# A change to a kernel

A Trainium2 kernel in Tile. Each change is traced through the code before it is run; then its result is given, and at the end why.

## The inputs

From the reference program:

~~~python
kernel_name = 'mk_cond_resid_d4_seqx_r4_9c0c0f'
~~~

The reference program's inputs, by name, type and shape:

~~~text
x: float32 [32, 64, 512]
itok_B_1_198: int32 [32]
itok_B_0_3: int32 [32]
itok_B_0_6: int32 [32]
itok_Bx257_0_4111: int32 [32, 257]
itok_B_37_3939: int32 [32]
L0_cond_weights: float32 [200, 64, 64]
L1_cond_W_base: float32 [512, 512]
L1_cond_Wt: float32 [512, 512]
L1_cond_A: float32 [4, 16, 512]
L1_cond_B_w: float32 [4, 512, 16]
L1_cond_Wp: float32 [512, 512]
L1_cond_scaling: float32 [4]
L2_cond_W: float32 [512, 512]
L2_cond_A: float32 [8, 16, 512]
L2_cond_Bm: float32 [8, 512, 16]
L2_cond_scalings: float32 [8]
L3_cond_Wq: float32 [512, 512]
L3_cond_Wk: float32 [256, 512]
L3_cond_Wv: float32 [256, 512]
L3_cond_Wo: float32 [512, 512]
L3_cond_q_norm_scale: float32 [64]
L3_cond_k_norm_scale: float32 [64]
L3_cond_k_blocks: float32 [4112, 4, 16, 64]
L3_cond_v_blocks: float32 [4112, 4, 16, 64]
~~~

## The kernel

This version passes the check below. Parts that the changes do not touch are left out, as marked.

~~~python
from contextlib import ExitStack
import concourse.bass as bass
import concourse.tile as tile
from concourse import mybir
from concourse._compat import with_exitstack
from concourse.masks import make_identity
F32 = mybir.dt.float32
I32 = mybir.dt.int32
AF = mybir.ActivationFunctionType
ALU = mybir.AluOpType
AX = mybir.AxisListType
PSUM = bass.MemoryType.PSUM
DRAM = bass.MemoryType.DRAM
B, T, D = 32, 64, 512
P = 128
NT = B * T // P
NC = D // P
H, G, HD = 8, 4, 64
BLOCK, NBLK, WINDOW = 16, 257, 256
WBLK = 21
WPOS = WBLK * BLOCK
KC = WPOS // 3
ENT = 5
E1, R1, E2, R2 = 4, 16, 8, 16
KV1, KVB = 3, 8
SCALE = 256.0**-0.5
EPS = 1e-6
# ... lines 28 to 33 left out
def cond_resid_kernel(
# ... lines 35 to 53 left out
    wqT: bass.AP,
    wkvT: bass.AP,
    woT: bass.AP,
    qns: bass.AP,
    kns: bass.AP,
    cache: bass.AP,
    invf: bass.AP,
    out: bass.AP,
):
    nc = tc.nc
    ctx.enter_context(
# ... lines 65 to 69 left out
    first.enter_context(
        tc.manual_schedule(engines={mybir.EngineType.DVE, mybir.EngineType.Activation})
    )
    const = ctx.enter_context(tc.tile_pool(name="const", bufs=1))
    wts = ctx.enter_context(tc.tile_pool(name="wts", bufs=1))
    keep = ctx.enter_context(tc.tile_pool(name="keep", bufs=1))
    dram = ctx.enter_context(tc.tile_pool(name="dram", bufs=1, space=DRAM))
    phase = ExitStack()
    lin = phase.enter_context(tc.tile_pool(name="lin", bufs=1))
# ... lines 79 to 84 stand in the diff
    def bank(name):
# ... lines 86 to 92 stand in the diff
    w0g = [lin.tile([P, PER, HD], F32, name=f"w0g{n}") for n in range(NG)]
    wds = [lin.tile([P, PER, P], F32, name=f"wd{n}") for n in range(2)]
    wq_s = wts.tile([P, NC, D], F32, name="wq_s")
    wkv_s = wts.tile([P, NC, D], F32, tag="kvo", name="wkv_s")
    prep_stack = ExitStack()
    prep = prep_stack.enter_context(tc.tile_pool(name="prep", bufs=1))
    NF = HD // 2
    ang = prep.tile([P, NT, NF], F32, name="ang")
    turns = prep.tile([P, NT * NF], F32, name="turns")
    red = prep.tile([P, NT * NF], F32, name="red")
    wbT_s = prep.tile([P, NC, D], F32, name="wbT_s")
    wb_s = prep.tile([P, NC, D], F32, name="wb_s")
    w2_s = prep.tile([P, NC, D], F32, name="w2_s")
    a2_s = prep.tile([P, NC, P], F32, name="a2_s")
    a1_s = prep.tile([P, NC, 2, N1], F32, name="a1_s")
    wt_s = prep.tile([P, NC, D], F32, name="wt_s")
# ... lines 109 to 115 stand in the diff
    def load_x(i):
        x0s[i] = xs.tile([P, D], F32, tag="x0", name=f"x0_{i}", bufs=6)
        nc.sync.dma_start(x0s[i], x[i * P : (i + 1) * P, :])
    part_i = const.tile([P, 1], I32, name="part_i")
    nc.gpsimd.iota(part_i, [[0, 1]], base=0, channel_multiplier=1)
    def part(op, by, name):
        ti = const.tile([P, 1], I32, name=name + "_i")
        nc.vector.tensor_scalar(ti, part_i, by, None, op0=op)
        tf = const.tile([P, 1], F32, name=name)
        nc.vector.tensor_copy(tf, ti)
        return tf
    t_p = part(ALU.bitwise_and, T - 1, "t_p")
# ... lines 128 to 144 stand in the diff
    adapters = []
    for name, idx, scal, ne in (("m_l1", idx1, scal1, E1), ("m_l2", idx2, scal2, E2)):
        ii = prep.tile([P, B], I32, name=name + "_i")
        nc.sync.dma_start(ii, idx.partition_broadcast(P))
        sb = prep.tile([P, ne], F32, name=name + "_s")
        nc.sync.dma_start(sb, scal.partition_broadcast(P))
        adapters.append((name, ne, ii, sb))
    for i in range(4):
        load_x(i)
    ident = const.tile([P, P], F32, name="ident")
    make_identity(nc, ident)
    for wd in wds:
# ... lines 157 to 166 stand in the diff
    def product_T(f, w, name):
        pt = bank(name)
# ... lines 169 to 179 stand in the diff
    for ic in range(NC):
        for k in range(NC):
            nc.tensor.transpose(
                turned_w[k][:, ic * P : (ic + 1) * P], wbT_s[:, ic, k * P : (k + 1) * P], ident
            )
    for k in range(NC):
# ... lines 186 to 197 stand in the diff
    for h in range(2):
        rows = slice(h * T, (h + 1) * T)
        mine = cond_f.rearrange("p (i h) -> p h i", h=2)[rows, h, :]
        nc.vector.tensor_scalar(
            wrow[rows, :], mine, float(T), t_p[rows, :], op0=ALU.mult, op1=ALU.add
        )
    def gather_w0(j):
        for n in range(PER):
            i = j * PER + n
            nc.gpsimd.indirect_dma_start(
                out=w0g[j][:, n, :],
                out_offset=None,
# ... lines 210 to 245 stand in the diff
        nc.vector.tensor_scalar(p1, p1, 4, None, op0=ALU.arith_shift_right)
        ws = const.tile([n, ki.shape[1]], F32, name=name + "_ws")
        nc.vector.tensor_scalar(ws, p1, -float(BLOCK), 0.0, op0=ALU.add, op1=ALU.max)
        nc.vector.tensor_scalar(ws, ws, float(NBLK - WBLK), None, op0=ALU.min)
        s0i = const.tile([n, ki.shape[1]], I32, name=name + "_s0i")
        nc.vector.tensor_scalar(s0i, ki, 4, None, op0=ALU.arith_shift_right)
# ... lines 252 to 272 stand in the diff
            want[:, w : w + 1],
            tab_f,
            op0=ALU.is_equal,
# ... lines 276 to 281 stand in the diff
    b_sel = {}
    m2T = prep.tile([P, D], F32, name="m2T")
    c12T = prep.tile([P, P], F32, name="c12T")
# ... lines 285 to 292 stand in the diff
                lhsT=wb_s[:, k, ic * P : (ic + 1) * P],
                rhs=w2_s[:, k, :],
                start=k == 0,
                stop=k == NC - 1,
# ... lines 297 to 302 stand in the diff
            for k in range(NC):
                nc.tensor.matmul(
                    pt[:, ic * n : (ic + 1) * n],
                    lhsT=w[:, k, ic * P : (ic + 1) * P],
                    rhs=f[:, k, :],
                    start=k == 0,
# ... lines 309 to 342 stand in the diff
    nc.vector.tensor_scalar(
        at_i, part_i, 4, E1 - 1, op0=ALU.logical_shift_right, op1=ALU.bitwise_and
    )
    e1_p = const.tile([P, 1], F32, name="e1_p")
    nc.vector.tensor_copy(e1_p, at_i)
    masks, index_f = [], []
    for (name, ne, ii, sb), ep in zip(adapters, (e1_p, e_p)):
        fi = prep.tile([P, B], F32, name=name + "_f")
        nc.vector.tensor_copy(fi, ii)
        index_f.append(fi)
        sx = prep.tile([P, ne], F32, name=name + "_x")
        sp = prep.tile([P, 1], F32, name=name + "_p")
        nc.vector.scalar_tensor_tensor(
# ... lines 356 to 359 left out
            op0=ALU.is_equal,
            op1=ALU.mult,
            accum_out=sp,
        )
        m = prep.tile([P, B], F32, name=name)
        nc.vector.tensor_scalar(m, fi, ep, sp, op0=ALU.is_equal, op1=ALU.mult)
        masks.append(m)
    pick1 = prep.tile([P, B, R1], F32, name="pick1")
    pick2 = prep.tile([P, B, R1], F32, name="pick2")
    for pick, m, n in ((pick2, masks[1], P), (pick1, masks[0], N1)):
        nc.vector.tensor_tensor(
            pick[:n],
            m[:n, :].unsqueeze(2).to_broadcast([n, B, R1]),
# ... lines 373 to 414 stand in the diff
        pos.unsqueeze(2).to_broadcast([P, NT, NF]),
        iv.unsqueeze(1).to_broadcast([P, NT, NF]),
        op=ALU.mult,
    )
    angf = ang.rearrange("p i f -> p (i f)")
    def turns_of(quarter):
        nc.vector.tensor_scalar(turns, angf, 1.0 / TWO_PI, quarter, op0=ALU.mult, op1=ALU.add)
        nc.vector.tensor_scalar(turns, turns, ROUND, None, op0=ALU.add)
        nc.vector.tensor_scalar(turns, turns, -ROUND, None, op0=ALU.add)
    def within_half(quarter):
        last = angf
        for part_of in (PI_1, PI_2, PI_3):
            nc.vector.scalar_tensor_tensor(
                red, turns, -part_of, last, op0=ALU.mult, op1=ALU.add
            )
            last = red
# ... lines 431 to 462 stand in the diff
        for c in chunks:
            nc.tensor.matmul(
                picked[c, 1],
                lhsT=m2T[:, c * P : (c + 1) * P],
                rhs=pick2.rearrange("p b r -> p (b r)"),
# ... lines 468 to 470 left out
        for c in chunks:
            for n in range(2):
                rows = slice(n * N1, (n + 1) * N1)
                nc.tensor.matmul(
                    picked[c, n],
                    lhsT=m1T[rows, c * P : (c + 1) * P],
                    rhs=pick1[rows].rearrange("p b r -> p (b r)"),
                    start=n == 0,
                    stop=True,
                )
# ... lines 481 to 486 stand in the diff
    )
    l_p = const.tile([P, 1], F32, name="l_p")
    nc.vector.tensor_copy(l_p, l_i)
    mine_e = const.tile([P, B], F32, name="mine_e")
    nc.vector.tensor_scalar(index_f[1], index_f[1], float(E1), None, op0=ALU.add)
    nc.vector.tensor_tensor(mine_e, index_f[1], index_f[0], op=ALU.subtract)
    nc.vector.scalar_tensor_tensor(
        mine_e, mine_e, l_p, index_f[0], op0=ALU.mult, op1=ALU.add
    )
    brow = const.tile([P, SETS], I32, name="brow")
    for q in range(Q):
        rows = slice(q * 2 * R1, (q + 1) * 2 * R1)
        nc.vector.tensor_scalar(
            brow[rows, :],
            mine_e.rearrange("p (s q) -> p q s", q=Q)[rows, q, :],
            float(R1),
            off_p[rows, :],
            op0=ALU.mult,
            op1=ALU.add,
        )
    own = const.tile([P, Q], F32, name="own")
    nc.vector.tensor_scalar(own, io_e[:, :Q], q_p, None, op0=ALU.is_equal)
    zs = {}
    def gather_ranked(j):
        b_sel[j] = xs.tile([P, 2, D], F32, tag="b_sel", name=f"b_sel_{j}")
        for n in range(2 * j, 2 * j + 2):
            nc.gpsimd.indirect_dma_start(
                out=b_sel[j][:, n % 2, :],
                out_offset=None,
                in_=ranked,
                in_offset=bass.IndirectOffsetOnAxis(ap=brow[:, n : n + 1], axis=0),
            )
    HT = GT // 2
# ... lines 520 to 541 stand in the diff
        zs[j] = z
    def layers12(j):
        into = x3p.tile([P, NC, GT], F32, name=f"x3T_{j}")
        pls = [bank(f"x3_{j}_{o}") for o in range(NC)]
        for o, pl in enumerate(pls):
            for c in range(NC):
                nc.tensor.matmul(
                    pl,
                    lhsT=mm_s[:, c, o * P : (o + 1) * P],
                    rhs=xTs[j][:, c, :],
# ... lines 552 to 554 left out
        for o, pl in enumerate(pls):
            for n in range(2):
                to = slice(n * HT, (n + 1) * HT)
                nc.tensor.matmul(
                    pl[:, to],
                    lhsT=b_sel[j][:, n, o * P : (o + 1) * P],
                    rhs=zs[j][:, to],
# ... lines 562 to 564 left out
            nc.scalar.copy(into[:, o, :], pl)
        xTs[j] = into
    for i in range(6, 10):
        load_x(i)
    layer0(1)
# ... lines 570 to 576 stand in the diff
    for n, (src, factor) in enumerate(((qns, -SCALE), (kns, 1.0))):
        g = prep.tile([P, HD], F32, name=f"g{n}")
        nc.sync.dma_start(g, src.partition_broadcast(P))
        nc.vector.tensor_scalar(g, g, 1.0, factor * HD**0.5, op0=ALU.add, op1=ALU.mult)
# ... lines 581 to 586 stand in the diff
    nc.vector.tensor_scalar(ent_t, ent_t, off_p[:KC, :], None, op0=ALU.add)
    lim = const.tile([KC, B], F32, name="lim")
    nc.vector.tensor_scalar(
        lim, kv_f[:KC, :], -1.0, float(NBLK * BLOCK), op0=ALU.mult, op1=ALU.add
    )
    nc.vector.tensor_scalar(lim, lim, float(T), None, op0=ALU.min)
    ent_ok = prep.tile([KC, B, ENT], F32, name="ent_ok")
    nc.vector.tensor_tensor(
        ent_ok, ent_t, lim.unsqueeze(2).to_broadcast([KC, B, ENT]), op=ALU.is_lt
    )
    tf = ent_t.rearrange("p b j -> p (b j)")
    of = ent_ok.rearrange("p b j -> p (b j)")
    nc.vector.scalar_tensor_tensor(of, tf, 0.0, of, op0=ALU.is_ge, op1=ALU.mult)
# ... lines 600 to 612 stand in the diff
    work_stack = ExitStack()
    work = far_side(work_stack, "work", 2)
    NOWN = 3 * B // NT
    def find_owners(i):
        m = work.tile([KC, NOWN, B * ENT], F32, tag="m", name=f"m_{i}", bufs=1)
        for n in range(NOWN):
            at = i * NOWN + n
            nc.vector.scalar_tensor_tensor(
                m[:, n, :],
                ent_blk,
                blk[:, at : at + 1],
                ent_tok,
                op0=ALU.is_equal,
                op1=ALU.mult,
            )
        nc.vector.tensor_reduce(owner[:, i * NOWN : (i + 1) * NOWN], m, axis=AX.X, op=ALU.max)
    tabs = {}
    def tables(j):
        for n in (1, 0):
            for i in range(j * PER, (j + 1) * PER):
                tabs[i, n] = qw.tile([P, 2, 2, NF], F32, tag=f"t{n}", name=f"t{n}_{i}", bufs=8)
                nc.vector.tensor_tensor(
                    tabs[i, n],
                    gains[:, n],
                    trig[:, :, i, :].unsqueeze(2).to_broadcast([P, 2, 2, NF]),
# ... lines 638 to 644 stand in the diff
        for part_of in turning(*args):
            part_of()
    def turning(pool, src, nh, tab, dst, name):
        a = dst.rearrange("p (h d) -> p h d", d=HD)
        s3 = src.rearrange("p (h d) -> p h d", d=HD)
        r = pool.tile([P, nh, HD], F32, tag=f"rb{nh}", name=name, bufs=1)
        def cosines():
            nc.vector.tensor_tensor(
                a,
                s3,
                tab[:, 0].rearrange("p s f -> p (s f)").unsqueeze(1).to_broadcast([P, nh, HD]),
                op=ALU.mult,
            )
        def sines():
            for s in range(2):
                to = slice(s * NF, (s + 1) * NF)
                of = slice((1 - s) * NF, (2 - s) * NF)
                nc.vector.tensor_tensor(
                    r[:, :, to],
                    s3[:, :, of],
                    tab[:, 1, s, :].unsqueeze(1).to_broadcast([P, nh, NF]),
                    op=ALU.mult,
                )
        def both_of():
            nc.vector.tensor_tensor(a, a, r, op=ALU.add)
        return cosines, sines, both_of
# ... lines 671 to 682 left out
    def keys_values(i, ssum):
# ... lines 684 to 691 left out
        nc.scalar.copy(nk[:, GW:], pkv[:, GW:])
        turned_by(work, pkv[:, :GW], G, tabs[i, 1], nk[:, :GW], f"kb_{i}")
    def put_keys(i):
        nc.sync.dma_start(newkv[i * P : (i + 1) * P, :], nks[i])
    def raw_queries(i, pq):
        for c in range(NC):
            nc.tensor.matmul(
                pq, lhsT=tokens(i, c), rhs=wq_s[:, c, :], start=c == 0, stop=c == NC - 1
            )
        qr = qrs[i] = qw.tile([P, D], F32, tag="qr", name=f"qr_{i}", bufs=4)
        nc.scalar.activation(qr, pq, AF.Square)
    def queries(i, pq, ssum):
        raw_queries(i, pq)
        sums(qrs[i], ssum)
        turned_by(qw, pq, H, tabs[i, 0], qrs[i], f"qb_{i}")
    def sums_of(i, n, name):
        return qw.tile([P, n], F32, tag=f"ss{n}", name=f"{name}_{i}", bufs=3)
    def turn_queries(i, pt):
        pt = pt.rearrange("p (c t) -> p c t", c=NC)
        for c in range(NC):
            nc.tensor.transpose(pt[:, c, :], qrs[i][:, c * P : (c + 1) * P], ident)
        qTs[i] = keepq.tile([P, 2, 2, 2, T], F32, tag="qT", name=f"qT_{i}", bufs=NT - PER)
        for gp in range(2):
            nc.scalar.copy(
# ... lines 716 to 741 stand in the diff
        ss = sums_of(i, G + H, "ss")
        keys_values(i, ss[:, :G])
        queries(i, bank(f"pq_{i}"), ss[:, G:])
        if i - 2 in qrs and i - 2 not in qTs:
            turn_back(i - 2)
        rooted(ss)
        scaled(nks[i][:, :GW], ss[:, :G], G)
        scaled(qrs[i], ss[:, G:], H)
        gather_some(stores)
# ... lines 751 to 772 stand in the diff
    both(1, 1)
    both(2, 1)
    both(3, 2)
# ... lines 776 to 800 stand in the diff
    def pool_of(name, bufs, **more):
        return ctx.enter_context(tc.tile_pool(name=name, bufs=bufs, reuse_waits="tile", **more))
    kvp2 = pool_of("kvp2", KVB - KV1)
    def load_old(b):
        pool = kvp if b % KVB < KV1 else kvp2
# ... lines 806 to 813 stand in the diff
        if i == 11:
            turn_back(9)
        if i == 12:
            turn_back(10)
# ... lines 818 to 825 stand in the diff
    def new_rows(b):
        rows = [new_row[:, c * B + b : c * B + b + 1] for c in range(3)]
        if b < KVB:
            now = const.tile([KC, 3], I32, name=f"now_{b}")
            nc.vector.tensor_copy(now, new_row.rearrange("k (c b) -> k b c", c=3)[:, b, :])
            rows = [now[:, c : c + 1] for c in range(3)]
        for c in range(3):
            nc.gpsimd.indirect_dma_start(
                out=kvts[b][:, c, :],
                out_offset=None,
                in_=newkv,
                in_offset=bass.IndirectOffsetOnAxis(ap=rows[c], axis=0),
                bounds_check=B * T - 1,
                oob_is_err=False,
            )
    def last_queries(i, pq):
        ss = sums_of(i, H, "qss")
        queries(i, pq, ss)
        rooted(ss)
        scaled(qrs[i], ss, H)
    last_queries(11, bank("pq_11"))
    new_rows(0)
    last_queries(12, bank("pq_12"))
# ... lines 849 to 855 left out
    att = pool_of("att", 2)
    ps_s = pool_of("ps_s", 3, space=PSUM)
    ps_t = pool_of("ps_t", 3, space=PSUM)
    ps_v = pool_of("ps_v", 1, space=PSUM)
    ps_f = pool_of("ps_f", 1, space=PSUM)
# ... lines 861 to 863 left out
        nc.scalar.activation(far, dist, AF.Square, bias=ncent[:, b : b + 1])
# ... lines 865 to 873 left out
        pk = ps_t.tile([P, 512], F32, tag="tr", name=f"pk_{b}_{gp}")
# ... lines 875 to 881 left out
    def scores_of(b, gp):
        pss, both = [], []
        tot = att.tile([P, 2], F32, tag="tot", name=f"tot_{b}_{gp}", bufs=4)
        for g2 in range(2):
            rows = slice(g2 * HD, (g2 + 1) * HD)
# ... lines 887 to 921 left out
            pp = ps_t.tile([P, 512], F32, tag="tr", name=f"pp_{b}_{gp}_{g2}")
# ... lines 923 to 949 left out
    def project(i):
# ... lines 951 to 968 left out
        y = att.tile([P, D], F32, tag="y", name=f"y_{i}", bufs=2)
        nc.scalar.copy(y, pf)
# ... lines 971 to 974 left out
    for n in range(-5, N + 3):
        if n == 8:
            first.close()
        if 0 <= n + 10 < N and steps[n + 10][1] == 0 and steps[n + 10][0] >= KV1:
            new_rows(steps[n + 10][0])
        if 0 <= n + 5 < N:
# ... lines 981 to 987 stand in the diff
            values_of(*steps[n - 1], pTs.pop(n - 1))
        if n % 4 == 1 and 0 <= (n - 5) // 4 < NT:
            project((n - 5) // 4)
        if 0 <= n + 2 < N:
            ss[n + 2] = finish(*ss[n + 2])
# ... lines 993 to 997 left out
            mask_in(steps[n + 4][0])
        if n == -5:
            last_queries(14, ps_v.tile([P, D], F32, tag="o", name="pq_14"))
            nc.scalar.activation(seen, seen, AF.Exp)
# ... lines 1002 to 1016 stand in the diff
    def flat(v, *shape):
        return np.ascontiguousarray(v).reshape(shape)
    wq = a["L3_cond_Wq"].reshape(2, 2, 2, HD, D).transpose(0, 2, 1, 3, 4).reshape(D, D)
    wo = a["L3_cond_Wo"].reshape(D, 2, 2, 2, HD).transpose(1, 3, 2, 4, 0)
    cache = np.stack([a["L3_cond_k_blocks"], a["L3_cond_v_blocks"]], axis=2)
    return {
        "x": flat(a["x"], B * T, D),
        "cond": a["itok_B_1_198"],
        "idx1": a["itok_B_0_3"],
        "idx2": a["itok_B_0_6"],
        "table": a["itok_Bx257_0_4111"],
        "kvlen": a["itok_B_37_3939"],
        "w0": flat(a["L0_cond_weights"], -1, HD),
        "wbT": flat(a["L1_cond_W_base"].T, D, D),
        "wt": a["L1_cond_Wt"],
        "a1T": flat(a["L1_cond_A"].transpose(2, 0, 1), D, E1 * R1),
        "b1": flat(a["L1_cond_B_w"].transpose(1, 0, 2), D, E1 * R1),
        "wpT": flat(a["L1_cond_Wp"].T, D, D),
        "scal1": a["L1_cond_scaling"],
        "w2T": flat(a["L2_cond_W"].T, D, D),
        "a2T": flat(a["L2_cond_A"].transpose(2, 0, 1), D, E2 * R2),
        "b2": flat(a["L2_cond_Bm"].transpose(0, 2, 1), E2 * R2, D),
        "scal2": a["L2_cond_scalings"],
        "wqT": flat(wq.T, D, D),
# ... lines 1041 to 1066 left out
~~~

## The check

Each version is built for the chip and then run in the instruction-level simulator with its race detector on. The run must end, and the outputs must be finite and agree with the reference within bounds. A version can fail by a data race, a semaphore race, a deadlock, NaN or inf, wrong values, a read of memory that it has not written, or a refusal by the build. The simulator fills memory that was never written with NaN and refuses most reads of bytes that still belong to an earlier tile. Tile gives a tile its slot at its first write; tiles of one tag take their slots in the order in which the code first writes them, while other ready work may be reordered; a deadlock over slots is found when the kernel is built.

## Change 1, to the kernel above

~~~diff
--- before.py
+++ after.py
@@ -79,6 +79,10 @@
     xs = phase.enter_context(tc.tile_pool(name="xs", bufs=2))
     ps_stack = ExitStack()
     ps_mm = ps_stack.enter_context(tc.tile_pool(name="ps_mm", bufs=8, space=PSUM))
+    def far_side(stack, name, bufs):
+        pool = tc.tile_pool(name=name, bufs=bufs, side="right", reuse_waits="tile")
+        return stack.enter_context(pool)
+    kvp = far_side(ctx, "kvp", KV1)
     newkv = dram.tile([B * T, 2 * G * HD], F32, name="newkv")
     windows = {b: dram.tile([KC, 6 * G * HD], F32, name=f"window{b}") for b in range(KV1, B)}
     ranked = dram.tile([E1 * R1 + E2 * R2, D], F32, name="ranked")
@@ -86,7 +90,7 @@
         return ps_mm.tile([P, 512], F32, tag="mm", name=name)
     cond_i = const.tile([P, B], I32, name="cond_i")
     kv_i = const.tile([P, B], I32, name="kv_i")
-    kvc_i = const.tile([B, 1], I32, name="kvc_i")
+    kvq_i = const.tile([P, 1], I32, name="kvq_i")
     N1 = E1 * R1
     NG, GT = 4, 512
     PER = GT // P
@@ -109,7 +113,7 @@
     b1_s = prep.tile([P, NC, N1], F32, name="b1_s")
     wp_s = prep.tile([P, NC, D], F32, name="wp_s")
     iv = prep.tile([P, HD // 2], F32, name="iv")
-    tab_i = prep.tile([B, NBLK], I32, name="tab_i")
+    tab_i = prep.tile([P, NBLK], I32, name="tab_i")
     x0s = {}
     def load_rows(t, src, eng):
         eng.dma_start(t, src.rearrange("(c p) n -> p c n", p=P))
@@ -128,17 +132,24 @@
     off_p = part(ALU.bitwise_and, BLOCK - 1, "off_p")
     e_p = part(ALU.logical_shift_right, 4, "e_p")
     q_p = part(ALU.logical_shift_right, 5, "q_p")
-    nc.sync.dma_start(cond_i, cond.partition_broadcast(P))
-    nc.sync.dma_start(a1_s[:, :, 0, :], a1T.rearrange("(p c) n -> p c n", c=NC))
-    for w_s, w, form in ((wt_s, wt, "(p c) n -> c p n"), (wbT_s, wbT, 0), (w2_s, w2T, 0)):
-        w = w.rearrange(form or "(c p) n -> c p n", p=P)
+    eps_t = const.tile([P, 1], F32, name="eps_t")
+    nc.vector.memset(eps_t, EPS * HD)
+    seen = const.tile([P, 1], F32, name="seen")
+    def load_quarters(w_s, w):
         for c in range(NC):
             eng = nc.scalar if c % 2 else nc.sync
-            eng.dma_start(w_s[:, c, :], w[c])
-    nc.sync.dma_start(kvc_i, kvlen.unsqueeze(1))
-    nc.sync.dma_start(tab_i, table)
+            eng.dma_start(w_s[:, c, :], w[c * P : (c + 1) * P, :])
+    nc.sync.dma_start(cond_i, cond.partition_broadcast(P))
+    load_quarters(wbT_s, wbT)
+    for q in range(4):
+        nc.scalar.dma_start(kvq_i[q * B : (q + 1) * B, :], kvlen.unsqueeze(1))
+    for q in range(4):
+        nc.scalar.dma_start(tab_i[q * B : (q + 1) * B, :], table)
+    nc.scalar.copy(seen, eps_t)
+    load_quarters(w2_s, w2T)
     nc.sync.dma_start(kv_i, kvlen.partition_broadcast(P))
-    for w_s, w in ((b1_s, b1), (wp_s, wpT)):
+    nc.sync.dma_start(a1_s[:, :, 0, :], a1T.rearrange("(p c) n -> p c n", c=NC))
+    for w_s, w in ((wt_s, wt), (b1_s, b1), (wp_s, wpT)):
         nc.sync.dma_start(w_s, w.rearrange("(p c) n -> p c n", c=NC))
     load_rows(a2_s, a2T, nc.sync)
     nc.sync.dma_start(iv, invf.partition_broadcast(P))
@@ -157,10 +168,6 @@
         nc.gpsimd.memset(wd, 0.0)
     ones = const.tile([P, P], F32, name="ones")
     nc.vector.memset(ones, 1.0)
-    eps_t = const.tile([P, 1], F32, name="eps_t")
-    nc.vector.memset(eps_t, EPS * HD)
-    seen = const.tile([P, 1], F32, name="seen")
-    nc.scalar.copy(seen, eps_t)
     def keep_given(w, c):
         diag = w[:, c, c * P : (c + 1) * P]
         nc.vector.tensor_tensor(diag, diag, ident, op=ALU.add)
@@ -169,11 +176,6 @@
         for k in range(NC):
             nc.tensor.matmul(pt, lhsT=f(k), rhs=w[:, k, :], start=k == 0, stop=k == NC - 1)
         return pt
-    m1T = prep.tile([P, D], F32, name="m1T")
-    nc.vector.tensor_copy(a1_s[:, :, 1, :], a1_s[:, :, 0, :])
-    nc.vector.tensor_copy(
-        m1T, product_T(lambda k: a1_s[:, k].rearrange("p n r -> p (n r)"), wt_s, "pa1")
-    )
     for c in range(NC):
         keep_given(wbT_s, c)
     turned_w = [bank(f"pw_{k}") for k in range(NC)]
@@ -186,12 +188,6 @@
         copy = nc.scalar.copy if k % 2 else nc.vector.tensor_copy
         copy(wb_s[:, k, :], turned_w[k])
         keep_given(w2_s, k)
-    def iota_f(shape, pattern, base, mult, name, pool=prep):
-        t = pool.tile(shape, F32, name=name)
-        nc.gpsimd.iota(
-            t, pattern, base=base, channel_multiplier=mult, allow_small_or_imprecise_dtypes=True
-        )
-        return t
     cond_f = const.tile([P, B], F32, name="cond_f")
     nc.vector.tensor_copy(cond_f, cond_i)
     wrow = const.tile([P, NT], I32, name="wrow")
@@ -210,36 +206,32 @@
                 in_=w0,
                 in_offset=bass.IndirectOffsetOnAxis(ap=wrow[:, i : i + 1], axis=0),
             )
+    WQ = WBLK // 3
+    def iota_f(shape, pattern, base, mult, name, pool=prep):
+        t = pool.tile(shape, F32, name=name)
+        nc.gpsimd.iota(
+            t, pattern, base=base, channel_multiplier=mult, allow_small_or_imprecise_dtypes=True
+        )
+        return t
     dist = iota_f([P, WPOS], [[-1, WPOS]], 0, 0, "dist", const)
     io_e = iota_f([P, R1], [[1, R1]], 0, 0, "io_e")
-    io_slot = iota_f([B, NBLK], [[1, NBLK]], 0, 0, "io_slot")
-    io_w = iota_f([B, WBLK + ENT], [[1, WBLK + ENT]], 0, 0, "io_w")
+    io_slot = iota_f([P, NBLK], [[1, NBLK]], 0, 0, "io_slot")
+    io_w = iota_f([P, WQ], [[1, WQ]], -WQ, 0, "io_w")
     ent_t = iota_f([KC, B, ENT], [[0, B], [BLOCK, ENT]], 0, 0, "ent_t")
     ent_base = iota_f([KC, B, ENT], [[T, B], [0, ENT]], 1, 0, "ent_base")
-    sel = prep.tile([WBLK, WPOS], F32, name="sel")
+    sel = prep.tile([WQ, KC], F32, name="sel")
     nc.gpsimd.memset(sel, 1.0)
     nc.gpsimd.affine_select(
-        sel, sel, [[1, WPOS]], ALU.is_ge, 0.0, base=0, channel_multiplier=-BLOCK
+        sel, sel, [[1, KC]], ALU.is_ge, 0.0, base=0, channel_multiplier=-BLOCK
     )
     nc.gpsimd.affine_select(
-        sel, sel, [[-1, WPOS]], ALU.is_ge, 0.0, base=BLOCK - 1, channel_multiplier=BLOCK
-    )
-    gather_w0(0)
+        sel, sel, [[-1, KC]], ALU.is_ge, 0.0, base=BLOCK - 1, channel_multiplier=BLOCK
+    )
+    for j in range(NG):
+        gather_w0(j)
     for i in range(4, 6):
         load_x(i)
     nc.sync.dma_start(ranked[N1:, :], b2)
-    load_rows(wkv_s, wkvT, nc.sync)
-    load_rows(wq_s, wqT, nc.sync)
-    for j in range(1, NG):
-        gather_w0(j)
-    kv_f = const.tile([P, B], F32, name="kv_f")
-    nc.vector.tensor_copy(kv_f, kv_i)
-    pos = const.tile([P, NT], F32, name="pos")
-    for h in range(2):
-        rows = slice(h * T, (h + 1) * T)
-        mine = kv_f.rearrange("p (i h) -> p h i", h=2)[rows, h, :]
-        nc.vector.tensor_scalar(pos[rows, :], mine, t_p[rows, :], None, op0=ALU.add)
-    nc.vector.tensor_scalar(dist, dist, t_p, None, op0=ALU.add)
     def blocks_of(ki, n, name):
         p1 = const.tile([n, ki.shape[1]], I32, name=name + "_p1")
         nc.vector.tensor_scalar(p1, ki, 1, None, op0=ALU.add)
@@ -252,21 +244,20 @@
         s0 = const.tile([n, ki.shape[1]], F32, name=name + "_s0")
         nc.vector.tensor_copy(s0, s0i)
         return ws, s0
-    ws, s0 = blocks_of(kv_i, P, "row")
-    kvmod = const.tile([P, B], F32, name="kvmod")
-    nc.vector.scalar_tensor_tensor(kvmod, s0, -float(BLOCK), kv_f, op0=ALU.mult, op1=ALU.add)
-    ncent = const.tile([P, B], F32, name="ncent")
-    nc.vector.scalar_tensor_tensor(ncent, ws, -float(BLOCK), kv_f, op0=ALU.mult, op1=ALU.add)
-    nc.vector.tensor_scalar(ncent, ncent, -(WINDOW - 1) / 2.0, None, op0=ALU.add)
-    wsc, s0c = blocks_of(kvc_i, B, "col")
-    tab_f = prep.tile([B, NBLK], F32, name="tab_f")
+    wsc, s0c = blocks_of(kvq_i, P, "col")
+    tab_f = prep.tile([P, NBLK], F32, name="tab_f")
     nc.vector.tensor_copy(tab_f, tab_i)
-    want = prep.tile([B, WBLK + ENT], F32, name="want")
-    nc.vector.tensor_scalar(want[:, :WBLK], io_w[:, :WBLK], wsc, None, op0=ALU.add)
-    nc.vector.tensor_scalar(want[:, WBLK:], io_w[:, :ENT], s0c, None, op0=ALU.add)
-    win = prep.tile([B, WBLK + ENT], F32, name="win")
-    hit = prep.tile([B, NBLK], F32, name="hit")
-    for w in range(WBLK + ENT):
+    first_q = const.tile([P, 1], F32, name="first_q")
+    nc.vector.tensor_scalar(first_q, q_p, 0.0, None, op0=ALU.is_equal)
+    origin = const.tile([P, 1], F32, name="origin")
+    nc.vector.scalar_tensor_tensor(origin, s0c, float(WQ), wsc, op0=ALU.add, op1=ALU.subtract)
+    nc.vector.scalar_tensor_tensor(origin, origin, first_q, wsc, op0=ALU.mult, op1=ALU.add)
+    nc.vector.scalar_tensor_tensor(origin, q_p, float(WQ), origin, op0=ALU.mult, op1=ALU.add)
+    want = prep.tile([P, WQ], F32, name="want")
+    nc.vector.tensor_scalar(want, io_w, origin, None, op0=ALU.add)
+    win = prep.tile([P, WQ], F32, name="win")
+    hit = prep.tile([P, NBLK], F32, name="hit")
+    for w in range(WQ):
         nc.vector.scalar_tensor_tensor(
             hit,
             io_slot,
@@ -276,6 +267,20 @@
             op1=ALU.mult,
             accum_out=win[:, w : w + 1],
         )
+    kv_f = const.tile([P, B], F32, name="kv_f")
+    nc.vector.tensor_copy(kv_f, kv_i)
+    pos = const.tile([P, NT], F32, name="pos")
+    for h in range(2):
+        rows = slice(h * T, (h + 1) * T)
+        mine = kv_f.rearrange("p (i h) -> p h i", h=2)[rows, h, :]
+        nc.vector.tensor_scalar(pos[rows, :], mine, t_p[rows, :], None, op0=ALU.add)
+    nc.vector.tensor_scalar(dist, dist, t_p, None, op0=ALU.add)
+    ws, s0 = blocks_of(kv_i, P, "row")
+    kvmod = const.tile([P, B], F32, name="kvmod")
+    nc.vector.scalar_tensor_tensor(kvmod, s0, -float(BLOCK), kv_f, op0=ALU.mult, op1=ALU.add)
+    ncent = const.tile([P, B], F32, name="ncent")
+    nc.vector.scalar_tensor_tensor(ncent, ws, -float(BLOCK), kv_f, op0=ALU.mult, op1=ALU.add)
+    nc.vector.tensor_scalar(ncent, ncent, -(WINDOW - 1) / 2.0, None, op0=ALU.add)
     mm_s = lin.tile([P, NC, D], F32, name="mm_s")
     SETS, Q = B // 4, 4
     a_sel = lin.tile([P, NC, B, 2, R1], F32, name="a_sel")
@@ -285,8 +290,22 @@
     p1 = prep.tile([N1, D], F32, name="p1")
     pbT = prep.tile([P, NC, N1], F32, name="pbT")
     nc.vector.memset(c12T, 0.0)
+    winT = prep.tile([WQ, P], F32, name="winT")
+    entd = prep.tile([B, B, ENT], F32, name="entd")
+    def turn_win():
+        pw = bank("pw")
+        nc.tensor.transpose(pw[:WQ, :P], win, ident)
+        nc.vector.tensor_copy(winT, pw[:WQ, :P])
+        nc.vector.tensor_tensor(
+            entd,
+            ident[:B, :B].unsqueeze(2).to_broadcast([B, B, ENT]),
+            win[:B, :ENT].unsqueeze(1).to_broadcast([B, B, ENT]),
+            op=ALU.mult,
+        )
     pms = [bank(f"pm_{ic}") for ic in range(NC)]
     for k in range(NC):
+        if k == NC - 1:
+            turn_win()
         for ic in range(NC):
             nc.tensor.matmul(
                 pms[ic],
@@ -297,6 +316,45 @@
             )
     for ic in range(NC):
         nc.scalar.copy(mm_s[:, ic, :], pms[ic])
+    pb = bank("pb")
+    nc.tensor.matmul(pb[:KC, : 3 * B], lhsT=sel, rhs=winT[:, B:], start=True, stop=True)
+    nc.tensor.matmul(
+        pb[:KC, 3 * B : 3 * B + B * ENT],
+        lhsT=ones[:B, :KC],
+        rhs=entd.rearrange("b c j -> b (c j)"),
+        start=True,
+        stop=True,
+    )
+    blk = const.tile([KC, 3 * B], F32, name="blk")
+    nc.vector.tensor_copy(blk, pb[:KC, : 3 * B])
+    old_row = const.tile([KC, 3 * B], I32, name="old_row")
+    nc.vector.tensor_scalar(
+        old_row, blk, float(BLOCK), off_p[:KC, :], op0=ALU.mult, op1=ALU.add
+    )
+    ent_blk = const.tile([KC, B * ENT], F32, name="ent_blk")
+    nc.vector.tensor_copy(ent_blk, pb[:KC, 3 * B : 3 * B + B * ENT])
+    kvts = {}
+    def gather_old(b):
+        t = kvp.tile([KC, 3, 2 * G * HD], F32, tag="kvt", name=f"old_{b}")
+        rows = const.tile([KC, 3], I32, name=f"at_{b}")
+        nc.vector.tensor_copy(rows, old_row.rearrange("k (c b) -> k b c", c=3)[:, b, :])
+        for c in range(3):
+            nc.gpsimd.indirect_dma_start(
+                out=t[:, c, :],
+                out_offset=None,
+                in_=cache,
+                in_offset=bass.IndirectOffsetOnAxis(ap=rows[:, c : c + 1], axis=0),
+            )
+        if b < KV1:
+            kvts[b] = t
+        else:
+            nc.sync.dma_start(windows[b], t.rearrange("k c n -> k (c n)"))
+    old = list(range(B))[::-1]
+    def gather_some(n):
+        for _ in range(n):
+            if old:
+                gather_old(old.pop(0))
+    gather_some(1)
     def product(w, f, n, name):
         pt = bank(name)
         for ic in range(NC):
@@ -309,34 +367,6 @@
                     stop=k == NC - 1,
                 )
         return pt[:, : NC * n].rearrange("p (c n) -> p c n", c=NC)
-    nc.scalar.copy(pbT, product(wp_s, b1_s, N1, "pb1"))
-    nc.scalar.copy(m2T, product_T(lambda k: a2_s[:, k, :], wb_s, "pa2"))
-    xTs = {}
-    def weights0(j):
-        wd = wds[j % 2]
-        for h in range(2):
-            half = slice(h * T, (h + 1) * T)
-            nc.vector.tensor_tensor(
-                wd[half, :, half],
-                w0g[j][half, :, :],
-                ident[half, half].unsqueeze(1).to_broadcast([T, PER, T]),
-                op=ALU.add,
-            )
-    def layer0(j):
-        wd = wds[j % 2]
-        t = xs.tile([P, NC, GT], F32, tag="xT", name=f"x1T_{j}", bufs=2)
-        for c in range(NC):
-            p0 = bank(f"p0_{j}_{c}")
-            for n in range(PER):
-                nc.tensor.matmul(
-                    p0[:, n * P : (n + 1) * P],
-                    lhsT=x0s[j * PER + n][:, c * P : (c + 1) * P],
-                    rhs=wd[:, n, :],
-                    start=True,
-                    stop=True,
-                )
-            nc.scalar.copy(t[:, c, :], p0)
-        xTs[j] = t
     same_r = const.tile([P, R1], F32, name="same_r")
     nc.vector.tensor_scalar(same_r, io_e, off_p, None, op0=ALU.is_equal)
     at_i = const.tile([P, 1], I32, name="at_i")
@@ -373,42 +403,45 @@
             same_r[:n, :].unsqueeze(1).to_broadcast([n, B, R1]),
             op=ALU.mult,
         )
+    m1T = prep.tile([P, D], F32, name="m1T")
+    nc.vector.tensor_copy(a1_s[:, :, 1, :], a1_s[:, :, 0, :])
+    nc.vector.tensor_copy(
+        m1T, product_T(lambda k: a1_s[:, k].rearrange("p n r -> p (n r)"), wt_s, "pa1")
+    )
+    nc.scalar.copy(pbT, product(wp_s, b1_s, N1, "pb1"))
+    nc.scalar.copy(m2T, product_T(lambda k: a2_s[:, k, :], wb_s, "pa2"))
+    xTs = {}
+    def weights0(j):
+        wd = wds[j % 2]
+        for h in range(2):
+            half = slice(h * T, (h + 1) * T)
+            nc.vector.tensor_tensor(
+                wd[half, :, half],
+                w0g[j][half, :, :],
+                ident[half, half].unsqueeze(1).to_broadcast([T, PER, T]),
+                op=ALU.add,
+            )
+    def layer0(j):
+        wd = wds[j % 2]
+        t = xs.tile([P, NC, GT], F32, tag="xT", name=f"x1T_{j}", bufs=2)
+        for c in range(NC):
+            p0 = bank(f"p0_{j}_{c}")
+            for n in range(PER):
+                nc.tensor.matmul(
+                    p0[:, n * P : (n + 1) * P],
+                    lhsT=x0s[j * PER + n][:, c * P : (c + 1) * P],
+                    rhs=wd[:, n, :],
+                    start=True,
+                    stop=True,
+                )
+            nc.scalar.copy(t[:, c, :], p0)
+        xTs[j] = t
+    gather_some(1)
+    load_rows(wkv_s, wkvT, nc.sync)
+    load_rows(wq_s, wqT, nc.sync)
     weights0(0)
     weights0(1)
-    pc = bank("pc")
-    for k in range(NC):
-        nc.tensor.matmul(
-            pc[:, :N1], lhsT=a2_s[:, k, :], rhs=pbT[:, k, :], start=k == 0, stop=k == NC - 1
-        )
-    nc.scalar.copy(c12T[:, N1:], pc[:, :N1])
-    pp1 = bank("pp1")
-    for k in range(NC):
-        nc.tensor.matmul(
-            pp1[:N1, :], lhsT=pbT[:, k, :], rhs=w2_s[:, k, :], start=k == 0, stop=k == NC - 1
-        )
-    nc.scalar.copy(p1, pp1[:N1, :])
-    nc.sync.dma_start(ranked[:N1, :], p1)
-    pw = bank("pw")
-    nc.tensor.transpose(pw[:WBLK, :B], win[:, :WBLK], ident[:B, :B])
-    winT = prep.tile([WBLK, B], F32, name="winT")
-    nc.vector.tensor_copy(winT, pw[:WBLK, :B])
-    entd = prep.tile([B, B, ENT], F32, name="entd")
-    nc.vector.tensor_tensor(
-        entd,
-        ident[:B, :B].unsqueeze(2).to_broadcast([B, B, ENT]),
-        win[:, WBLK:].unsqueeze(1).to_broadcast([B, B, ENT]),
-        op=ALU.mult,
-    )
-    p12 = bank("p12")
-    nc.tensor.matmul(
-        p12, lhsT=c12T, rhs=pick2.rearrange("p b r -> p (b r)"), start=True, stop=True
-    )
-    nc.vector.tensor_tensor(
-        pick1[N1:],
-        p12[N1:, :].rearrange("p (b r) -> p b r", r=R1),
-        masks[0][N1:, :].unsqueeze(2).to_broadcast([N1, B, R1]),
-        op=ALU.mult,
-    )
+    gather_some(1)
     trig = keep.tile([P, 2, NT, NF], F32, name="trig")
     nc.vector.tensor_tensor(
         ang,
@@ -431,32 +464,33 @@
         nc.vector.tensor_scalar(red, red, quarter * TWO_PI, PI_MAX, op0=ALU.add, op1=ALU.min)
         nc.vector.tensor_scalar(red, red, -PI_MAX, None, op0=ALU.max)
     turns_of(0.25)
+    within_half(0.25)
+    gather_some(1)
+    pc = bank("pc")
+    for k in range(NC):
+        nc.tensor.matmul(
+            pc[:, :N1], lhsT=a2_s[:, k, :], rhs=pbT[:, k, :], start=k == 0, stop=k == NC - 1
+        )
+    nc.scalar.copy(c12T[:, N1:], pc[:, :N1])
+    pp1 = bank("pp1")
+    for k in range(NC):
+        nc.tensor.matmul(
+            pp1[:N1, :], lhsT=pbT[:, k, :], rhs=w2_s[:, k, :], start=k == 0, stop=k == NC - 1
+        )
+    nc.scalar.copy(p1, pp1[:N1, :])
+    nc.sync.dma_start(ranked[:N1, :], p1)
+    p12 = bank("p12")
+    nc.tensor.matmul(
+        p12, lhsT=c12T, rhs=pick2.rearrange("p b r -> p (b r)"), start=True, stop=True
+    )
+    nc.vector.tensor_tensor(
+        pick1[N1:],
+        p12[N1:, :].rearrange("p (b r) -> p b r", r=R1),
+        masks[0][N1:, :].unsqueeze(2).to_broadcast([N1, B, R1]),
+        op=ALU.mult,
+    )
+    gather_some(1)
     layer0(0)
-    pe = bank("pe")
-    nc.tensor.matmul(
-        pe[:KC, : B * ENT],
-        lhsT=ones[:B, :KC],
-        rhs=entd.rearrange("b c j -> b (c j)"),
-        start=True,
-        stop=True,
-    )
-    pb = bank("pb")
-    for c in range(3):
-        nc.tensor.matmul(
-            pb[:KC, c * B : (c + 1) * B],
-            lhsT=sel[:, c * KC : (c + 1) * KC],
-            rhs=winT,
-            start=True,
-            stop=True,
-        )
-    ent_blk = const.tile([KC, B * ENT], F32, name="ent_blk")
-    nc.vector.tensor_copy(ent_blk, pe[:KC, : B * ENT])
-    blk = const.tile([KC, 3 * B], F32, name="blk")
-    nc.vector.tensor_copy(blk, pb[:KC, : 3 * B])
-    old_row = const.tile([KC, 3 * B], I32, name="old_row")
-    nc.vector.tensor_scalar(
-        old_row, blk, float(BLOCK), off_p[:KC, :], op0=ALU.mult, op1=ALU.add
-    )
     for half in range(2):
         chunks = range(2 * half, 2 * half + 2)
         picked = {(c, n): bank(f"psel_{c}_{n}") for c in chunks for n in range(2)}
@@ -481,6 +515,7 @@
         for c in chunks:
             for n, copy in enumerate((nc.scalar.copy, nc.vector.tensor_copy)):
                 copy(a_sel[:, c, :, n, :], picked[c, n].rearrange("p (b r) -> p b r", r=R1))
+        gather_some(1)
     l_i = const.tile([P, 1], I32, name="l_i")
     nc.vector.tensor_scalar(
         l_i, part_i, 4, 1, op0=ALU.logical_shift_right, op1=ALU.bitwise_and
@@ -520,22 +555,21 @@
     def ranks(j):
         pz = bank(f"z_{j}")
         for n in range(2):
-            to = slice(n * HT, (n + 1) * HT)
-            b0 = (2 * j + n) * Q
             for c in range(NC):
-                nc.tensor.matmul(
-                    pz[:, to],
-                    lhsT=a_sel[:, c, b0 : b0 + Q].rearrange("p q l r -> p (q l r)"),
-                    rhs=xTs[j][:, c, to],
-                    start=c == 0,
-                    stop=c == NC - 1,
-                )
+                for q in range(Q):
+                    b = n * Q + q
+                    nc.tensor.matmul(
+                        pz[q * 2 * R1 : (q + 1) * 2 * R1, n * T : (n + 1) * T],
+                        lhsT=a_sel[:, c, j * 2 * Q + b].rearrange("p l r -> p (l r)"),
+                        rhs=xTs[j][:, c, b * T : (b + 1) * T],
+                        start=c == 0,
+                        stop=c == NC - 1,
+                    )
         z = xs.tile([P, GT], F32, tag="z", name=f"zs_{j}", bufs=2)
         for n in range(2):
-            to = slice(n * HT, (n + 1) * HT)
             nc.vector.tensor_tensor(
-                z[:, to].rearrange("p (b t) -> p b t", t=T),
-                pz[:, to].rearrange("p (b t) -> p b t", t=T),
+                z[:, n * HT : (n + 1) * HT].rearrange("p (b t) -> p b t", t=T),
+                pz[:, n * T : (n + 1) * T].unsqueeze(1).to_broadcast([P, Q, T]),
                 own.unsqueeze(2).to_broadcast([P, Q, T]),
                 op=ALU.mult,
             )
@@ -570,7 +604,7 @@
     for n, quarter in enumerate((0.25, 0.0)):
         if n:
             turns_of(quarter)
-        within_half(quarter)
+            within_half(quarter)
         nc.scalar.activation(trig[:, n].rearrange("p i f -> p (i f)"), red, AF.Sin)
     ranks(0)
     gains = const.tile([P, 2, 2, 2, NF], F32, name="gains")
@@ -581,6 +615,8 @@
         nc.vector.tensor_copy(gains[:, n, 0], g.rearrange("p (s f) -> p s f", s=2))
         nc.vector.tensor_scalar(gains[:, n, 1, 0], g[:, NF:], -1.0, None, op0=ALU.mult)
         nc.vector.tensor_copy(gains[:, n, 1, 1], g[:, :NF])
+    gather_ranked(0)
+    gather_some(1)
     nc.vector.tensor_tensor(
         ent_t, ent_t, kvmod[:KC, :].unsqueeze(2).to_broadcast([KC, B, ENT]), op=ALU.subtract
     )
@@ -600,13 +636,11 @@
     nc.vector.tensor_tensor(ent_t, ent_t, ent_base, op=ALU.add)
     ent_tok = const.tile([KC, B * ENT], F32, name="ent_tok")
     nc.vector.tensor_tensor(ent_tok, tf, of, op=ALU.mult)
+    gather_some(1)
+    gather_ranked(1)
     owner = const.tile([KC, 3 * B], F32, name="owner")
     new_row = const.tile([KC, 3 * B], I32, name="new_row")
     prep_stack.close()
-    def far_side(stack, name, bufs):
-        pool = tc.tile_pool(name=name, bufs=bufs, side="right", reuse_waits="tile")
-        return stack.enter_context(pool)
-    kvp = far_side(ctx, "kvp", KV1)
     x3p = far_side(ctx, "x3p", 1)
     keepq = far_side(ctx, "keepq", 1)
     qw = far_side(ctx, "qw", 2)
@@ -638,7 +672,7 @@
                     op=ALU.mult,
                 )
     GW = G * HD
-    kvts, qTs, qrs, nks = {}, {}, {}, {}
+    qTs, qrs, nks = {}, {}, {}
     def tokens(i, c):
         return xTs[i // PER][:, c, (i % PER) * P : (i % PER + 1) * P]
     def turned_by(*args):
@@ -716,26 +750,6 @@
                 qTs[i][:, gp].rearrange("p b h t -> p h b t"),
                 pt[:, 2 * gp : 2 * gp + 2, :].rearrange("p h (b t) -> p h b t", b=2),
             )
-    def gather_old(b):
-        t = kvp.tile([KC, 3, 2 * G * HD], F32, tag="kvt", name=f"old_{b}")
-        for c in range(3):
-            nc.gpsimd.indirect_dma_start(
-                out=t[:, c, :],
-                out_offset=None,
-                in_=cache,
-                in_offset=bass.IndirectOffsetOnAxis(
-                    ap=old_row[:, c * B + b : c * B + b + 1], axis=0
-                ),
-            )
-        if b < KV1:
-            kvts[b] = t
-        else:
-            nc.sync.dma_start(windows[b], t.rearrange("k c n -> k (c n)"))
-    old = list(range(B))[::-1]
-    def gather_some(n):
-        for _ in range(n):
-            if old:
-                gather_old(old.pop(0))
     def turn_back(i):
         turn_queries(i, bank(f"qT_ps_{i}"))
     def both(i, stores):
@@ -751,22 +765,21 @@
         put_keys(i)
     for i in range(10, 14):
         load_x(i)
-    gather_ranked(0)
-    gather_some(2)
-    gather_ranked(1)
-    gather_some(1)
-    gather_some(4)
-    gather_ranked(2)
     layers12(0)
     tables(0)
+    gather_some(1)
     for i in range(3):
         find_owners(i)
+    gather_some(1)
     ranks(1)
     weights0(2)
     weights0(3)
+    gather_some(1)
+    gather_ranked(2)
     tables(1)
     for i in range(3, 6):
         find_owners(i)
+    gather_some(1)
     layers12(1)
     both(0, 1)
     gather_ranked(3)
@@ -776,25 +789,30 @@
     layer0(2)
     for i in range(14, 16):
         load_x(i)
-    both(4, 2)
+    both(4, 1)
     both(5, 1)
     both(6, 1)
     both(7, 2)
-    gather_some(B)
     ranks(2)
     turn_back(6)
     for i in range(6, 11):
         find_owners(i)
+        if i % 2 == 0:
+            gather_some(1)
     layer0(3)
     layers12(2)
     turn_back(7)
     ranks(3)
     for i in range(11, 16):
         find_owners(i)
+        if i % 2:
+            gather_some(1)
     none = const.tile([KC, 3 * B], F32, name="none")
     nc.vector.tensor_scalar(none, owner, 0.0, 2.0 * B * T, op0=ALU.is_equal, op1=ALU.mult)
     nc.vector.scalar_tensor_tensor(new_row, owner, -1.0, none, op0=ALU.add, op1=ALU.add)
+    gather_some(1)
     tables(2)
+    gather_some(1)
     tables(3)
     layers12(3)
     phase.close()
@@ -806,8 +824,10 @@
         kvts[b] = pool.tile([KC, 3, 2 * G * HD], F32, tag="kvt", name=f"kvt_{b}")
         nc.sync.dma_start(kvts[b].rearrange("k c n -> k (c n)"), windows[b])
     for i in range(8, 11):
-        both(i, 0)
-    load_old(KV1)
+        load_old(i - 8 + KV1)
+        both(i, 1)
+    for i in (6, 7):
+        load_old(i)
     for i in range(11, NT):
         ss = sums_of(i, G, "kss")
         keys_values(i, ss)
@@ -818,8 +838,6 @@
         rooted(ss)
         scaled(nks[i][:, :GW], ss, G)
         put_keys(i)
-        if i != NT - 2:
-            load_old(i - 7 if i < NT - 2 else KVB - 1)
     work_stack.close()
     wo_s = wts.tile([P, NC, D], F32, tag="kvo", name="wo_s")
     load_rows(wo_s, woT, nc.sync)
@@ -981,7 +999,7 @@
             keys_of(*steps[n + 5])
         if n in (3, 7, 11, 15):
             i = NT - PER + n // 4
-            turn_queries(i, ps_t.tile([P, D], F32, tag="tr", name=f"qT_ps_{i}"))
+            turn_queries(i, ps_f.tile([P, D], F32, tag="f", name=f"qT_ps_{i}"))
         if 0 <= n < N:
             pTs[n] = turned(*steps[n], ss.pop(n))
         if 0 <= n - 1 < N:
@@ -1002,15 +1020,17 @@
         if n == -4:
             pq = ps_f.tile([P, D], F32, tag="f", name="pq_15")
             raw_queries(NT - 1, pq)
+            raw = att.tile([P, D], F32, tag="raw", name="raw_15", bufs=1)
+            nc.scalar.copy(raw, pq)
         if n == 0:
             rstd = sums_of(NT - 1, H, "qss")
             sums(qrs[NT - 1], rstd)
             nc.vector.tensor_scalar(rstd, rstd, EPS * HD, None, op0=ALU.add)
             nc.gpsimd.tensor_tensor(rstd, rstd, minus_half, op=ALU.pow)
-            parts = turning(qw, pq, H, tabs[NT - 1, 0], qrs[NT - 1], "qb_15")
-        if 1 <= n <= 3:
-            parts[n - 1]()
-        if n == 7:
+            parts = turning(qw, raw, H, tabs[NT - 1, 0], qrs[NT - 1], "qb_15")
+        if n in (5, 6, 9):
+            parts[(5, 6, 9).index(n)]()
+        if n == 13:
             scaled(qrs[NT - 1], rstd, H)
 def _laid_out(a):
     import numpy as np
~~~

### Trace

1. The diff, hunk by hunk.
- `far_side` and `kvp` (3 slots of 6144 B) open at the start.
- `kvq_i` and `tab_i` go to 128 partitions; loads are reordered, some onto the ACT queue.
- `eps_t`/`seen`, the `m1T` product and `iota_f` move.
- `io_w`, `want`, `win` take WQ = 7 columns; `origin` and `first_q` are new.
- `turn_win` sits inside the `pms` loop; `pb` also takes the entry matmul.
- `gather_old` moves up, with its own `at_{b}` rows; `gather_some` calls are spread out.
- `weights0`, `layer0`, `within_half(0.25)` and the `pc`/`pp1`/`p12` block move.
- `ranks` uses 32-row output slices; `gather_ranked(0)` and `gather_ranked(1)` move up; `load_old` calls move.
- The tail uses `ps_f` for turned queries and a `raw` copy of `pq`, with the parts at n = 5, 6, 9 and 13.

2. Do the new indices name the same blocks? `io_w` runs -7..-1. `first_q` is 1 for partitions 0..31. `origin` becomes `(s0c+7-wsc)*first_q+wsc`, then `+7*q_p`. For q=0, `want` = s0c+i, with i<7 covering ENT=5. For q=1, 2, 3 it is wsc+i, wsc+7+i, wsc+14+i, the 21 window blocks. All four 32-row quarters of `kvq_i` and `tab_i` are written by the loops over `q`. The values agree.

3. `turn_win` transposes `win` [128,7] into `pw[:7,:128]`. `winT[:, B:]` is [7,96], column c*32+b for quarter c+1. `sel` is [7,112], one where 16w <= k <= 16w+15, and 7*16 = 112 = KC. So `blk[k, c*32+b]` is block 7c + k//16, which equals (112c+k)//16. `entd` reads `win[:32,:5]`, the q=0 quarter. Both `pb` matmuls use `start=True` in one bank: columns 0..95, then 96..255. The first is a single finished matmul, so clearing its bits loses nothing; the Trainium skill's PSUM page says that the bits, not the data, are cleared.

4. Is there a bank cycle when `pw` is asked for mid-accumulation? `turned_w` takes four of eight slots and `pms` the other four. `pw` is the ninth and takes the slot of `pw_0`, whose evacuation `copy(wb_s[:, k, :], turned_w[k])` precedes it in the code. `win` does not depend on `pms`, and the DVE list reaches `win` without waiting on them. No cycle.

5. `ranks`: n=0, c=0, q=0..3 writes partitions 0, 32, 64, 96 onward, columns 0..63; n=1 writes columns 64..127. Each group has its own quadrant, and n is the outer loop, so the n=1 start on quadrant q comes after the n=0 group there has ended. M = 2*16 = 32. The Trainium skill's TensorE page allows output starts at 0/32/64/96. The last index is b=7: `a_sel[:, c, 8j+7]` and tokens 448..511. DVE broadcasts `pz[:, n*T:(n+1)*T]` over q and multiplies by `own[p,q] = (q == q_p)`, so row quadrant q keeps only batch n*4+q. This is the earlier masked result. Columns 128 and above are never read.

6. Are there exactly enough gathers now that `gather_some(B)` is gone? One each after `old_row`, the `layer0` definition, `weights0(1)`, `within_half` and `pick1`: 5. The half loop brings 7. After `gains` and after `ent_tok`: 9. After `tables(0)`, owners 0..2, `weights0(3)` and owners 3..5: 13. `both` 0..7 with 1,1,1,2,1,1,1,2: 23. Owners 6, 8, 10: 26. Owners 11, 13, 15: 29. After `none`, then after `tables(2)`: 31. `both(8,1)` makes 32. So b=0 arrives before `new_rows(0)`.

7. Can the `kvp` slots deadlock? The held tiles are b=2, 1, 0, numbers 30, 31, 32. Number 32 takes the slot of b=3, number 29, which its window store releases. `load_old(3)`, before `both(8,1)`, reads `windows[3]`, stored at number 29, and uses `kvp2`, since 3 >= KV1. The loads are 3, 4, 5, then 6, 7, the five slots of `kvp2`. They wait for the phase's space, whose last readers in `layers12(3)` come earlier in the code. `put_keys` may queue behind them, but nothing in `layers12(3)` needs it.

8. Other slot chains. `b_sel` has 2 slots: `gather_ranked(2)` now follows `layers12(0)`, and number 3 follows `layers12(1)`. The `ranked` writes of `b2` and `p1` both precede `gather_ranked(0)`. `load_x` keeps its place after the `layer0` that frees each slot.

9. Moved reads. `wt_s` now loads as "(p c) n -> p c n", the same layout as its former "c p n" slices, and matches `a1_s`. `kv_f` still precedes `pos`, and `pos` precedes `ang`. `within_half(0.25)` fills `red` before the first Sin, and the loop calls it again only for n=1. `m1T` is written before the half loop. `old_row`, `kvts` and `windows` exist before the first gather. Each `at_{b}` is written by DVE from `old_row` first.

10. Space in bytes, early: wts 16384, lin 32768, xs 40960, keep 4096, const about 10500, kvp 18432, prep about 74000; near 197000 of about 212992. Later, with x3p 32768, keepq 24576, qw about 19000 and work about 13000, the sum is near 212300. Part of `work` is left out, so that total is not exact. Of the change's own growth there, the 32 `at_{b}` tiles and two small columns are about 1 KiB. The printed lines show no overflow, but the margin is thin. In the tail, `raw` adds 2048 B after lin and xs have gone.

11. Tail: can `ps_f`, one slot, block? `pq_15` is read by Square and by `nc.scalar.copy(raw, pq)` at n=-4, and is then free. `turn_queries` takes it at 3, 7, 11, 15 and `project` at 5, 9, 13, each evacuated at once. `raw` is read at n=5 and 6. The sum read of the squares at n=0 precedes the overwrite at 5. `sines` writes its buffer at 6, `both_of` reads it at 9, scaling is at 13, and the transposes of `qrs[15]` are at 15. `first.close()` at n=8 frees the order, but Tile still tracks these tile dependencies.

12. Weighing: every index, bank and slot chain closes. The riskiest new access is the 32-row accumulation of `ranks` in one shared bank, closed by the n-outer loop and separate quadrants. The remaining doubt is the later SBUF total and a builder rule on output partition 96. The forecast is a pass.

Verdict before the run: it passes the check (chance of passing: 80 in 100).

### Result

The version passed the check.

## Why change 1 passed

A near version produced NaN or inf:

~~~text
NonfiniteError: window3_83 has 172032 nan elements, 100%
~~~

From that version to this one:

~~~diff
--- before.py
+++ after.py
@@ -786,5 +786,5 @@
     both(1, 1)
     both(2, 1)
-    both(3, 1)
+    both(3, 2)
     layer0(2)
     for i in range(14, 16):
@@ -793,10 +793,10 @@
     both(5, 1)
     both(6, 1)
-    both(7, 1)
+    both(7, 2)
     ranks(2)
     turn_back(6)
     for i in range(6, 11):
         find_owners(i)
-        if i % 2:
+        if i % 2 == 0:
             gather_some(1)
     layer0(3)
@@ -826,5 +826,5 @@
     for i in range(8, 11):
         load_old(i - 8 + KV1)
-        both(i, 2 if i == 8 else B)
+        both(i, 1)
     for i in (6, 7):
         load_old(i)
~~~

The weakest place is the order of `load_old(i - 8 + KV1)` against the gather that fills the window. `old` runs from 31 down to 0, so b=3 is the 29th gather. In the passing code 7 gathers come by the end of the half loop, 9 by `ent_tok`, 13 before `both(0, 1)`, 23 after `both(7, 2)`, 26 after owners 6, 8 and 10, 29 after owners 11, 13 and 15, and 31 after `tables(2)`. So the store into `windows[3]` stands in the code before its load, and `both(8, 1)` brings the 32nd, b=0.

The near version has `both(3, 1)`, `both(7, 1)` and `if i % 2:`, which at owners 7 and 9 gives two gathers instead of three. That makes 28, ending at b=4. `load_old(3)` then comes first, and `both(8, 2)` stores `windows[3]` after it.

The message fits exactly: KC × 6 × G × HD = 112 × 1536 = 172032 elements, 100% NaN, so none of `window3` was written. The rule comes from the code and the stated check: in this kernel, Tile's own dependencies order a read only behind a write already traced, and unwritten memory holds NaN.

On a chip. No chip run of this version is shown, and a pass in the simulator leaves that open.

The trace in hindsight. The forecast was right. Steps 6 and 7 decided it: the recount gives 31 gathers before the loads, with b=3 at number 29 and its store ahead of `load_old(3)`. Slot counts also hold: 3, 4, 5, 6, 7 fill KVB - KV1 = 5. Step 12 named the `ranks` accumulation as the riskiest access, while the near version broke on the gather count, which that step does not mention. The pass settles, for the checker, the doubts on SBUF space and on output partition 96. Step 10 rested on an estimate for `work`, and step 11 on the left-out body of `project` for the use of `ps_f`.

To carry over. When a change spreads producer calls that pop from a list and moves a consumer earlier, count the calls in code order and check that the entry the first consumer reads was popped and stored before it.
